# A change to a kernel

A Trainium2 kernel in raw Bass. Each change is traced through the code before it is run; then its result is given, and at the end why.

## The inputs

From the reference program:

~~~python
kernel_name = 'mk_perceiver_d4_seqx_r2_40ef1f'
~~~

The reference program's inputs, by name, type and shape:

~~~text
x: float32 [8, 64, 512]
ctx_1024: float32 [8, 512, 512]
mask_BxSxS2_ff0: float32 [8, 64, 512]
L0_xattn_Wq: float32 [512, 512]
L0_xattn_bq: float32 [512]
L0_xattn_Wk: float32 [512, 512]
L0_xattn_bk: float32 [512]
L0_xattn_Wv: float32 [512, 512]
L0_xattn_bv: float32 [512]
L0_xattn_Wo: float32 [512, 512]
L0_xattn_bo: float32 [512]
L0_attn_w_qkv: float32 [1536, 512]
L0_attn_w_proj: float32 [512, 512]
L0_ffn_ln_scale: float32 [512]
L0_ffn_ln_bias: float32 [512]
L0_ffn_gate_w: float32 [8, 512]
L0_ffn_Wg: float32 [8, 512, 1024]
L0_ffn_Wu: float32 [8, 512, 1024]
L0_ffn_Wd: float32 [8, 1024, 512]
L0_ffn_sWg: float32 [512, 1024]
L0_ffn_sWu: float32 [512, 1024]
L0_ffn_sWd: float32 [1024, 512]
L1_xattn_Wq: float32 [512, 512]
L1_xattn_Wk: float32 [512, 512]
L1_xattn_Wv: float32 [512, 512]
L1_xattn_Wo: float32 [512, 512]
L1_xattn_pre_g: float32 [512]
L1_xattn_pre_b: float32 [512]
L1_xattn_ln_g: float32 [512]
L1_xattn_ln_b: float32 [512]
L1_attn_in_proj_W: float32 [4096, 512]
L1_attn_in_proj_b: float32 [4096]
L1_attn_conv_w: float32 [1024, 4]
L1_attn_conv_b: float32 [1024]
L1_attn_dyn_W: float32 [96, 1024]
L1_attn_dyn_b: float32 [96]
L1_attn_dt_c: float32 [32]
L1_attn_selB_W: float32 [64, 1024]
L1_attn_selC_W: float32 [64, 1024]
L1_attn_seldt_W: float32 [32, 1024]
L1_attn_beta_W: float32 [32, 1024]
L1_attn_beta_b: float32 [32]
L1_attn_rg_W: float32 [32, 1024]
L1_attn_rg_b: float32 [32]
L1_attn_ug_W: float32 [32, 1024]
L1_attn_ug_b: float32 [32]
L1_attn_Q_W: float32 [2048, 1024]
L1_attn_out_W: float32 [512, 1024]
L1_attn_D: float32 [1024]
L1_attn_rms_w: float32 [512]
L1_attn_gn_w: float32 [1024]
L1_attn_gn_b: float32 [1024]
L1_ffn_gate_W: float32 [512, 4]
L1_ffn_gate_b: float32 [4]
L1_ffn_W1: float32 [4, 512, 512]
L1_ffn_b1: float32 [4, 512]
L1_ffn_g1: float32 [4, 512]
L1_ffn_be1: float32 [4, 512]
L1_ffn_W2: float32 [4, 512, 512]
L1_ffn_b2: float32 [4, 512]
L1_ffn_g2: float32 [4, 512]
L1_ffn_be2: float32 [4, 512]
L2_xattn_Wq: float32 [512, 512]
L2_xattn_bq: float32 [512]
L2_xattn_Wk: float32 [512, 512]
L2_xattn_bk: float32 [512]
L2_xattn_Wv: float32 [512, 512]
L2_xattn_bv: float32 [512]
L2_attn_ln1_g: float32 [2, 512]
L2_attn_ln1_b: float32 [2, 512]
L2_attn_wq: float32 [2, 512, 512]
L2_attn_bq: float32 [2, 512]
L2_attn_wk: float32 [2, 512, 512]
L2_attn_bk: float32 [2, 512]
L2_attn_wv: float32 [2, 512, 512]
L2_attn_bv: float32 [2, 512]
L2_attn_wo: float32 [2, 512, 512]
L2_attn_bo: float32 [2, 512]
L2_attn_ln2_g: float32 [2, 512]
L2_attn_ln2_b: float32 [2, 512]
L2_attn_w1: float32 [2, 512, 2048]
L2_attn_b1: float32 [2, 2048]
L2_attn_w2: float32 [2, 2048, 512]
L2_attn_b2: float32 [2, 512]
L2_attn_lnf_g: float32 [512]
L2_attn_lnf_b: float32 [512]
L2_ffn_Wg: float32 [512, 8]
L2_ffn_W1: float32 [8, 512, 2048]
L2_ffn_W2: float32 [8, 2048, 512]
L3_xattn_Wq: float32 [512, 512]
L3_xattn_bq: float32 [512]
L3_xattn_Wk: float32 [512, 512]
L3_xattn_bk: float32 [512]
L3_xattn_Wv: float32 [512, 512]
L3_xattn_bv: float32 [512]
L3_xattn_Wo: float32 [512, 512]
L3_xattn_bo: float32 [512]
L3_attn_Wq: float32 [512, 512]
L3_attn_bq: float32 [512]
L3_attn_Wk: float32 [512, 512]
L3_attn_bk: float32 [512]
L3_attn_Wv: float32 [512, 512]
L3_attn_bv: float32 [512]
L3_attn_Wo: float32 [512, 512]
L3_attn_bo: float32 [512]
L3_attn_W1: float32 [512, 2048]
L3_attn_b1: float32 [2048]
L3_attn_W2: float32 [2048, 512]
L3_attn_b2: float32 [512]
L3_attn_g1: float32 [512]
L3_attn_beta1: float32 [512]
L3_attn_g2: float32 [512]
L3_attn_beta2: float32 [512]
L3_ffn_gate_w: float32 [32, 512]
L3_ffn_gate_b: float32 [32]
L3_ffn_w1: float32 [32, 513, 2048]
L3_ffn_w2: float32 [32, 2049, 512]
~~~

## The kernel

This version passes the check below. Parts that the changes do not touch are left out, as marked.

~~~python
from contextlib import ExitStack, contextmanager
import numpy as np
import concourse.bass as bass
from concourse import mybir
F32 = mybir.dt.float32
ACT = mybir.ActivationFunctionType
ALU = mybir.AluOpType
X = mybir.AxisListType.X
P = 128
B, S, D = 8, 64, 512
N = B * S
T = N // P
C = D // P
# ... lines 14 to 19 left out
        self.sem, self.made, self.base = sem, 0, 0
    def up(self, n=1):
        self.made += n * Signal.times
        return self.sem, n
    def at(self, n):
        return self.sem, self.base + n
# ... lines 26 to 49 left out
        self.yT = self.sb("normed_features", [P, C, N])
        self.ident = self.sb("identity", [P, P])
        self.ones = self.sb("ones_rows", [P, P])
# ... lines 53 to 59 left out
        self.ps = ctx.enter_context(nc.psum_tensor("banks", [P, 8, 512], F32))
# ... lines 61 to 63 left out
    def local(self, **shapes):
        with ExitStack() as s:
            self.count += 1
            yield [s.enter_context(self.nc.sbuf_tensor(f"{n}_{self.count}", sh, F32)) for n, sh in shapes.items()]
# ... lines 68 to 95 left out
    made, x_landed, filled = m.sig("constants_made"), m.sig("x_landed"), m.fresh("slots_filled")
# ... lines 97 to 115 left out
        for dst, src in pairs:
# ... lines 117 to 122 left out
def normalise(m, dst, src, eps, rms=False, dstT=None, scale=None, bias=None, ahead=None, vectors=None):
    summed, ready, rooted = m.sig("moments_step"), m.sig("variance_ready"), m.sig("rstd_ready")
    normed, turned = m.sig("tile_normed"), m.sig("turned")
# ... lines 126 to 191 left out
    product, taken_a, taken_v = m.sig("features_product"), m.sig("features_taken_act"), m.sig("features_taken_dve")
# ... lines 193 to 240 left out
def linear_tokens(m, dst, srcT, w, buf, kchunks, brow=None, add=None, sent=None, ahead=None):
    landed, product = m.sig("weights_landed_0"), m.sig("tokens_product")
    with m.block() as block:
        there = (sent.sem, sent.made) if sent else landed.at(16)
        @block.sync
        def _(sp):
            if not sent:
                sp.dma_start(buf[:], w).then_inc(*landed.up(16))
            start_loads(sp, ahead)
        @block.tensor
        def _(pe):
            pe.wait_ge(*there)
            for t in range(T):
                for k in range(kchunks):
                    ins = pe.matmul(m.ps[:, t, :], srcT[:, k, t * P:(t + 1) * P], buf[:, k, :],
                                    start=(k == 0), stop=(k == kchunks - 1))
                ins.then_inc(*product.up())
        @block.vector
        def _(dve):
            step = Chain(dve, m.sig("tokens_step"))
            if brow is not None and add is not None:
                dve.wait_ge(*there)
                for t in range(T):
                    ins = dve.tensor_tensor(dst[:, t, :], add[:, t, :], brow[:, t, :] if brow is m.y else brow, ALU.add)
                step(ins)
            for t in range(T):
                dve.wait_ge(*product.at(t + 1))
                if add is not None:
                    dve.tensor_tensor(dst[:, t, :], m.ps[:, t, :], (add if brow is None else dst)[:, t, :], ALU.add)
                elif brow is not None:
                    dve.tensor_tensor(dst[:, t, :], m.ps[:, t, :], brow, ALU.add)
                else:
                    dve.tensor_copy(dst[:, t, :], m.ps[:, t, :])
# ... lines 274 to 281 left out
def cross_attention(m, oT, qT, hd, scale, wkb, wvb, ctxT, kbias=None, vbias=None, mask=None, clip=None, knorm=None,
                    ahead=None):
    J = D // hd // 2
    G = P // hd
    R = 4
# ... lines 287 to 293 left out
    projected, k_taken, v_taken, q_spread = s("kv_projected"), s("k_taken"), s("v_taken"), s("q_spread")
    scored, max_ready, exp_done, inverted, scaled = s("scored"), s("max_ready"), s("probs_exp"), s("sum_inverted"), s("probs_scaled")
    turned, turned_taken, attended, o_taken = s("probs_turned"), s("probs_turned_taken"), s("attended"), s("attended_taken")
# ... lines 297 to 301 left out
    with m.local(kT=[P, 2, C, SK], v=[P, 2, KC, D], qs=[P, 2, C, S],
# ... lines 303 to 306 left out
        ps = m.ps
# ... lines 308 to 385 left out
            def scores(par, g):
                for r in range(G):
                    rows = slice(hd * r, hd * r + hd)
                    for half in range(2):
                        c = 2 * g + half
                        ins = pe.matmul(ps[S * half:S * half + S, 2 + r, :], qs[rows, par, c, :], kT[rows, par, c, :],
                                        start=True, stop=True)
                ins.then_inc(*scored.up())
# ... lines 394 to 405 left out
            def attend(b, par, g):
                pe.wait_ge(*turned_taken.at(TBN + J * b + G * g + G))
                if g == 0:
                    pe.wait_ge(*v_taken.at(KC * b + KC))
                    pe.wait_ge(*o_taken.at(b + 1))
                for half in range(2):
                    c = 2 * g + half
                    for k in range(KC):
                        for r in range(G):
                            rows = slice(hd * r, hd * r + hd)
                            ins = pe.matmul(ps[rows, 6, c * S:(c + 1) * S], v[:, par, k, c * P + hd * r:c * P + hd * r + hd],
                                            prT[:, G * g + r, k, S * half:S * half + S],
                                            start=(k == 0), stop=(k == KC - 1))
                ins.then_inc(*attended.up())
# ... lines 420 to 447 left out
            def spread(b, par, first=False):
                if not first:
                    act.wait_ge(*scored.at(2 * b - 1))
                act.activation(qs[:, par, :, :], qT[:].rearrange("p c (b n) -> p b c n", b=B)[:, b, :, :], ACT.Copy)\
                   .then_inc(*q_spread.up())
# ... lines 453 to 462 left out
            def power(b, par, j):
                act.wait_ge(*max_ready.at(J * b + j + 1))
                src = sc[:, j % 2, :] if pre else ps[:, 2 + j % G, :]
                act.activation(pr[:, j % R, :], src, ACT.Exp, bias=col[:, par, j, 1:2],
                               scale=1.0 if mask is not None else scale,
                               accum_out=col[:, par, j, 2:3]).then_inc(*exp_done.up())
# ... lines 469 to 505 left out
        def _(dve):
# ... lines 507 to 521 left out
            def row_max(b, par, j, step, first=False):
                dve.wait_ge(*scored.at(2 * b + j // G + 1))
                src = ps[:, 2 + j % G, :]
# ... lines 525 to 531 left out
                if pre:
                    src = sc[:, j % 2, :]
# ... lines 534 to 536 left out
            def invert(b, par, j):
                dve.wait_ge(*exp_done.at(J * b + j + 1))
                dve.reciprocal(col[:, par, j, 3:4], col[:, par, j, 2:3]).then_inc(*inverted.up())
            def take_v(b, par, r):
                dve.wait_ge(*projected.at(UN * b + C + r + 1))
                if vbias is None:
                    dve.tensor_copy(v[:, par, r, :], ps[:, r % 2, :]).then_inc(*v_taken.up())
                else:
                    dve.tensor_tensor(v[:, par, r, :], ps[:, r % 2, :], vbias, ALU.add).then_inc(*v_taken.up())
# ... lines 546 to 557 left out
            def body(b, par, last, step):
                end = last and par == 1
                for j in range(J):
                    dve.wait_ge(*turned.at(J * b + j + 1))
                    dve.tensor_copy(prT[:, j % RP, :, :], ps[:, TB[j % 2], :].rearrange("p (k n) -> p k n", k=KC))\
                       .then_inc(*turned_taken.up())
# ... lines 564 to 569 left out
                    if not end:
                        for u in range(U * j, U * j + U):
                            if u >= C:
                                take_v(b + 1, 1 - par, u - C)
                    if j + 2 < J:
                        invert(b, par, j + 2)
                    elif not end:
                        invert(b + 1, 1 - par, j + 2 - J)
                dve.wait_ge(*attended.at(2 * b + 2))
                ins = dve.tensor_copy(oT[:].rearrange("p c (b n) -> p b c n", b=B)[:, b, :, :],
# ... lines 580 to 725 stand in the diff
    with m.local(qT=[P, C, N], oT=[P, C, N], w=[P, C, D], bv=[P, D], bo=[P, D], b=[P, 2, C],
                 wkb=[P, C, D], wvb=[P, C, D], ctxT=[P, 2, C, SK]) as (qT, oT, w, bv, bo, b, wkb, wvb, ctxT):
        normalise(m, m.y, m.x, 1e-5, dstT=m.yT, ahead=(
            vectors, (w[:], d["L0_xattn_Wq"]), (b[:, 0, :], d["L0_xattn_bq"]), (b[:, 1, :], d["L0_xattn_bk"]),
            (bv[:], d["L0_xattn_bv"].partition_broadcast(P)), (bo[:], d["L0_xattn_bo"].partition_broadcast(P))))
        linear_features(m, [(qT, None, w, m.yT, b[:, 0, :], ACT.Identity)], sent=vectors,
                        ahead=first_loads(m, wkb, wvb, ctxT, d["L0_xattn_Wk"], d["L0_xattn_Wv"]))
        cross_attention(m, oT, qT, 32, 32 ** -0.5, wkb, wvb, ctxT, b[:, 1, :], bv[:],
                        mask=d["mask"], ahead=(out_sent, (w[:], d["L0_xattn_Wo"])))
        linear_tokens(m, m.x, oT, None, w, C, bo[:], m.x, sent=out_sent)
# ... lines 736 to 750 stand in the diff
    with m.local(qT=[P, C, N], oT=[P, C, N], w=[P, C, D], bv=[P, D], bo=[P, D], b=[P, 2, C],
                 wkb=[P, C, D], wvb=[P, C, D], ctxT=[P, 2, C, SK]) as (qT, oT, w, bv, bo, b, wkb, wvb, ctxT):
        normalise(m, m.y, m.x, 1e-5, dstT=m.yT, ahead=(
            vectors, (w[:], d["L3_xattn_Wq"]), (b[:, 0, :], d["L3_xattn_bq"]), (b[:, 1, :], d["L3_xattn_bk"]),
            (bv[:], d["L3_xattn_bv"].partition_broadcast(P)), (bo[:], d["L3_xattn_bo"].partition_broadcast(P))))
        linear_features(m, [(qT, None, w, m.yT, b[:, 0, :], ACT.Identity)], sent=vectors,
                        ahead=first_loads(m, wkb, wvb, ctxT, d["L3_xattn_Wk"], d["L3_xattn_Wv"]))
        cross_attention(m, oT, qT, 32, 32 ** -0.5, wkb, wvb, ctxT, b[:, 1, :], bv[:],
                        ahead=(out_sent, (w[:], d["L3_xattn_Wo"])))
        linear_tokens(m, m.x, oT, None, w, C, bo[:], m.x, sent=out_sent)
def gate_scores(m, weights, srcT, E, brow=None, sent=None, ahead=None):
    scored = m.sig("gate_scored")
    with m.block() as block:
        send(block, ahead)
        @block.tensor
        def _(pe):
            pe.wait_ge(sent.sem, sent.made)
# ... lines 768 to 773 left out
            ins.then_inc(*scored.up())
def route(m, w, E, k, before, normal, eps=0.0, renormal=True):
    step_s, centred, powered = m.sig("route_step"), m.sig("route_centred"), m.sig("route_exp")
    with m.local(sc=[P, T, E], one=[P, T], cmp=[P, T, E, E], eq=[P, T, E, E], sel=[P, T, E]) as \
            (sc, one, cmp, eq, sel), m.block() as block:
        @block.scalar
        def _(act):
            act.wait_ge(*centred.at(1))
            act.activation(sc[:], sc[:], ACT.Exp).then_inc(*powered.up())
        @block.vector
        def _(dve):
            step = Chain(dve, step_s)
            wide = lambda a: a.unsqueeze(2).to_broadcast([P, T, E])
            step(dve.tensor_copy(sc[:], m.ps[:, 0, 0:T * E].rearrange("p (t e) -> p t e", t=T)))
            step(dve.tensor_reduce(one[:], sc[:], X, ALU.max))
            dve.tensor_tensor(sc[:], sc[:], wide(one[:]), ALU.subtract).then_inc(*centred.up())
            dve.wait_ge(*powered.at(1))
# ... lines 791 to 809 left out
def L0_ffn(m):
    d, E, F = m.d, 8, 1024
    FC = F // P
    H, HALF = 64, 512
# ... lines 814 to 817 left out
    R = 8
    s = m.sig
    vectors = s("gate_vectors")
    landed = [s(f"unit_landed{r}") for r in range(R)]
    made, centred, powered, step_s = s("sort_constants"), s("route_centred"), s("route_exp"), s("route_step")
    var_ready, rooted, scored = s("gate_var"), s("gate_rstd"), s("gate_scored")
# ... lines 824 to 829 left out
    turned, act_took, dve_took = s("slot_h_turned"), s("slot_hT_act"), s("slot_hT_dve")
    down_done, o_taken, back = s("slot_down"), s("slot_o_taken"), [m.fresh(f"rows_back{t}") for t in range(T)]
# ... lines 832 to 853 left out
    with m.local(ring=[P, R, C * F], gw=[P, C, E], gws=[P, 2, C, E], ln=[P, 2, C], before=[P, E, E], place=[P, E]) as \
            (ring, gw, gws, ln, before, place):
        def rows_of(u, k):
            return ring[:, u % R, :].rearrange("p (k f) -> p k f", k=k)
        def pairs_of(u):
            name, slot = units[u]
            if name == "up":
                part = ring[:, u % R, :].rearrange("p (two k f) -> p two k f", two=2, k=C)
                cols = slice(HALF * slot, HALF * slot + HALF)
# ... lines 863 to 874 left out
        with m.local(hs=[P, FC, N], xt=[P, 2, D], xT=[P, 2, C, P], sg=[P, 2, HALF], h=[P, F], hT=[P, FC, P], o=[P, 2, D],
                     w=[P, T, E], sc=[P, T, E], sel=[P, T, E], pos=[P, T, E], tmp=[P, T, E], one=[P, T],
                     cmp=[P, T, E, E], eq=[P, T, E, E], tri=[P, P], full=[P, P], nb=[P, 5, E], least=[P, 2, T],
                     share=[P, 2, T], marks=[1, 2 * E], idf=[1, 2 * E]) as \
# ... lines 879 to 1190 left out
    vectors, out_sent = m.sig("vectors_and_Wq"), m.sig("Wo_sent")
    with m.local(qT=[P, C, N], oT=[P, C, N], w=[P, C, D], pre=[P, 2, C], ln=[P, 2, C], rows=[P, 2, D],
                 wkb=[P, C, D], wvb=[P, C, D], ctxT=[P, 2, C, SK]) as (qT, oT, w, pre, ln, rows, wkb, wvb, ctxT):
# ... lines 1194 to 1205 left out
        product, gelu_done, step_s = m.sig("tokens_product"), m.sig("gelu_done"), m.sig("gelu_step")
# ... lines 1207 to 1230 left out
    turned = m.sig("turned")
# ... lines 1232 to 1246 left out
    vectors, first_sent = s("gate_vectors"), s("first_expert_sent")
    w1_landed, w2_landed = s("e1_landed"), s("e2_landed")
    first, second, var_ready, rooted = s("e_first"), s("e_second"), s("e_var"), s("e_rstd")
    hidden, normed, turned, relued, step_s = s("e_hidden_normed"), s("e_normed"), s("e_turned"), s("e_relu"), s("e_step")
    with m.local(w=[P, T, E], gw=[P, C, E], gb=[1, E], before=[P, E, E], w1=[P, C, D], w2=[P, C, D], h=[P, T, D],
                 o=[P, T, D], hT=[P, C, N], b1=[P, E, D], b2=[P, E, D], g1=[P, E, C], be1=[P, E, C], g2=[P, E, D],
                 be2=[P, E, D]) as (w, gw, gb, before, w1, w2, h, o, hT, b1, b2, g1, be1, g2, be2):
# ... lines 1254 to 1360 left out
def L2_xattn(m):
    d = m.d
    scale = (D / 16) ** 0.5
    s = m.sig
    ctxt_landed, ctx_landed = [s("pair_ctxT_landed0"), s("pair_ctxT_landed1")], [s("pair_ctx_landed0"), s("pair_ctx_landed1")]
    scored, max_ready, powered, scaled = s("pair_scored"), s("pair_max_ready"), s("pair_exp"), s("pair_scaled")
    turned, taken, attended, o_taken, step_s = s("pair_turned"), s("pair_turned_taken"), s("pair_attended"), s("pair_attended_taken"), s("pair_step")
    biased, o_turned = s("pair_bias_scored"), s("pair_output_turned")
    with m.local(qT=[P, C, N], q2T=[P, C, N], w=[P, C, D], w2=[P, C, D], b=[P, 2, C], bv=[P, D],
# ... lines 1370 to 1373 left out
        vectors, k_sent = s("vectors_and_Wq"), s("Wk_sent")
# ... lines 1375 to 1381 left out
        with m.local(pr=[P, 2, SK], prT=[P, 2, KC, P], o=[P, 2, D],
# ... lines 1383 to 1393 left out
            def _(pe):
# ... lines 1395 to 1399 left out
                def scores(t):
                    pe.wait_ge(*ctxt_landed[t % 2].at(16 * (t // 2)))
                    if t >= 2:
                        pe.wait_ge(*powered.at(t - 1))
                    for c in range(C):
                        for half in range(2):
                            ins = pe.matmul(ps[64 * half:64 * half + 64, t % 2, :],
                                            q2T[:, c, t * P + 64 * half:t * P + 64 * half + 64],
                                            ctxT[:, t % 2, half, c, :], start=(c == 0), stop=(c == C - 1))
                    ins.then_inc(*scored.up())
                def turn_probs(t):
                    pe.wait_ge(*powered.at(t + 1))
                    if t >= 2:
                        pe.wait_ge(*taken.at(t - 1))
                    for k in range(KC):
                        ins = pe.transpose(ps[:, 2 + t % 2, k * P:(k + 1) * P], pr[:, t % 2, k * P:(k + 1) * P],
                                           m.ident[:])
                    ins.then_inc(*turned.up())
                def attend(t):
                    pe.wait_ge(*ctx_landed[t % 2].at(16 * (t // 2)))
                    pe.wait_ge(*taken.at(t + 1))
                    if t >= 2:
                        pe.wait_ge(*scaled.at(t - 1))
                    for k in range(KC):
                        for half in range(2):
                            ins = pe.matmul(ps[64 * half:64 * half + 64, 4 + t % 2, :],
                                            prT[:, t % 2, k, 64 * half:64 * half + 64], ctx[:, t % 2, half, k, :],
                                            start=(k == 0), stop=(k == KC - 1))
                    ins.then_inc(*attended.up())
                def turn_output(t):
                    pe.wait_ge(*scaled.at(t + 1))
                    if t >= 1:
                        pe.wait_ge(*o_taken.at(t))
                    for c in range(C):
                        ins = pe.transpose(ps[:, 6, c * P:(c + 1) * P], o[:, t % 2, c * P:(c + 1) * P], m.ident[:])
                    ins.then_inc(*o_turned.up())
# ... lines 1436 to 1446 left out
            def _(act):
                def power(t):
                    act.wait_ge(*max_ready.at(t + 1))
                    if t >= 2:
                        act.wait_ge(*turned.at(t - 1))
                    act.activation(pr[:, t % 2, :], ps[:, t % 2, :], ACT.Exp, bias=col[:, t, 2:3], scale=scale,
                                   accum_out=col[:, t, 3:4]).then_inc(*powered.up())
                def take_output(t):
                    act.wait_ge(*o_turned.at(t + 1))
                    act.activation(m.yT[:, :, t * P:(t + 1) * P], ps[:, 6, :].rearrange("p (c n) -> p c n", c=C),
                                   ACT.Copy).then_inc(*o_taken.up())
# ... lines 1458 to 1466 left out
            def _(dve):
                step = Chain(dve, step_s)
                def row_max(t):
                    dve.wait_ge(*scored.at(t + 1))
# ... lines 1471 to 1474 left out
                def take_probs(t):
                    dve.wait_ge(*turned.at(t + 1))
                    dve.tensor_copy(prT[:, t % 2, :, :], ps[:, 2 + t % 2, :].rearrange("p (k n) -> p k n", k=KC))\
                       .then_inc(*taken.up())
                def scale_output(t):
                    step(dve.reciprocal(col[:, t, 4:5], col[:, t, 3:4]))
                    dve.wait_ge(*attended.at(t + 1))
                    if t >= 2:
                        dve.wait_ge(*o_turned.at(t - 1))
# ... lines 1484 to 1489 left out
                for t in range(T):
                    take_probs(t)
                    if t + 2 < T:
                        row_max(t + 2)
                    scale_output(t)
        linear_tokens(m, m.x, m.yT, None, w, C, bv[:], m.x, sent=vectors)
def transformer_layer(m, z, n, ln1, wq, bq, wk, bk, wv, bv, wo, bo, ln2, w1, b1, w2, b2, act, allowed=None, rope=None):
    d = m.d
    FF = 2048
    q_sent, v_sent, out_sent, ffn_sent = m.sig("Wq_sent"), m.sig("Wv_sent"), m.sig("Wo_sent"), m.sig("ffn_weights_sent")
# ... lines 1500 to 1508 stand in the diff
                (wqo[:], d[wq]), (bvr[:], d[bv].partition_broadcast(P)), (bor[:], d[bo].partition_broadcast(P)),
                *([(bound[:], d[allowed])] if allowed else []),
                *([(perm[:], d["rope_turn"]), (trig[:], d["rope_trig"])] if rope else [])))
# ... lines 1512 to 1526 stand in the diff
    turned, sin_s, cos_s = m.sig("pairs_turned"), m.sig("sin_multiplied"), m.sig("cos_multiplied")
    with m.local(tmp=[P, 2 * C, N]) as (tmp,), m.block() as block:
        over = lambda a: a.unsqueeze(1).to_broadcast([P, B, S])
        part = lambda n: (qT, kT)[n // C][:, n % C, :].rearrange("p (b s) -> p b s", b=B)
        by_batch = lambda a: a.rearrange("p (b s) -> p b s", b=B)
        @block.tensor
        def _(pe):
            for n in range(2 * C):
                pe.matmul(m.ps[:, n, :], perm[:], (qT, kT)[n // C][:, n % C, :], start=True, stop=True)\
                  .then_inc(*turned.up())
        @block.gpsimd
        def _(pool):
            for n in range(2 * C):
                pool.wait_ge(*turned.at(n + 1))
                pool.tensor_tensor(part(n), part(n), over(trig[:, 0, :]), ALU.mult).then_inc(*cos_s.up())
        @block.vector
        def _(dve):
            for n in range(2 * C):
                dve.wait_ge(*turned.at(n + 1))
# ... lines 1546 to 1551 left out
def L2_attn(m):
    normalise(m, m.y, m.x, 1e-5)
    with m.local(n=[P, T, D]) as (n,):
        for i in range(2):
            g = lambda a: f"L2_attn_{a}_{i}"
            transformer_layer(m, m.y, n, (g("ln1_g"), g("ln1_b")), g("wq"), g("bq"), g("wk"), g("bk"), g("wv"), g("bv"),
                              g("wo"), g("bo"), (g("ln2_g"), g("ln2_b")), g("w1"), g("b1"), g("w2"), g("b2"), ACT.Gelu,
                              allowed="strided")
        with m.local(rows=[P, 2, D]) as (rows,):
# ... lines 1561 to 1563 left out
            with m.block() as block:
                @block.vector
                def _(dve):
                    step = Chain(dve, scaled)
                    over = lambda a: a.unsqueeze(1).to_broadcast([P, T, D])
                    dve.wait_ge(rows_sent.sem, rows_sent.made)
# ... lines 1570 to 1575 left out
    with m.local(n=[P, T, D]) as (n,):
# ... lines 1577 to 1579 left out
def L2_ffn(m):
# ... lines 1581 to 1583 left out
    vectors = s("switch_vectors")
    w1_landed = [[s(f"switch_w1_landed{odd}{i}") for i in range(4)] for odd in range(2)]
    w2_landed = [s(f"switch_w2_landed{i}") for i in range(4)]
    with m.local(xT=[P, C, E + 1, SL], cmbT=[P, E, N], wa=[P, 2, 4, C, 512], wb=[P, 4, 4, D]) as (xT, cmbT, wa, wb):
        with m.local(w=[P, T, E], gw=[P, C, E], before=[P, E, E], earlier=[P, P], place=[P, CAP], one=[P, T, E],
# ... lines 1589 to 1597 left out
            chosen, counted, step_s, dispatched = s("chosen"), s("counted"), s("dispatch_step"), s("dispatched")
            gathered, gathered_taken, weighed, c_turned = s("gathered"), s("gathered_taken"), s("weighed"), s("combine_turned")
            zeroed, c_taken = s("dispatch_zeroed"), s("combine_turned_taken")
# ... lines 1601 to 1662 left out
        up_done, gelu_done, turned, mine_ready = s("switch_up"), s("switch_gelu"), s("switch_turned"), s("switch_mine_ready")
        taken = [s("switch_turned_taken_dve"), s("switch_turned_taken_act")]
        down_done, o_taken, combined, cleared = s("switch_down"), s("switch_o_taken"), s("switch_combined"), s("switch_cleared")
        HALF = 64
        with m.local(mine=[P, 2, C, SL], cm=[P, 2, N], hq=[P, 2, 512], hT=[P, 2, 512], o=[P, 2, D]) as \
# ... lines 1668 to 1764 left out
    vectors = s("last_vectors")
    with m.local(kept=[E, B, S], mT=[P, C, E + 1, B], oT=[P, C, B, E], b1c=[P, E, FC], b2c=[P, E, C],
                 wa=[P, 2, Q, F], wb=[P, 2, Q, Q, D], fold=[P, B], gw=[P, C, E], gb=[E, 1]) as \
# ... lines 1768 to 1775 left out
        scored, centred, powered, step_s = s("gate_scored"), s("route_centred"), s("route_exp"), s("route_step")
        kept_ready, k_turned, kt_taken, merged, merged_taken = s("kept_ready"), s("kept_turned"), s("kept_turned_taken"), s("merged"), s("merged_taken")
        with m.local(sc=[E, B, S], left=[E, B, S], top=[E, B, 8], one=[E, B], keptT=[P, T, E]) as \
# ... lines 1779 to 1842 left out
        biased, h_ready, parts_copied, summed, o_taken = s("last_biased"), s("last_h_ready"), s("last_parts_copied"), s("last_summed"), s("last_o_taken")
        mine_ready, zeroed = s("last_mine_ready"), s("last_zeroed")
        with m.local(hq=[P, 512], pre=[P, FC, B], h=[P, FC, B4], part=[P, D],
                     mine=[P, 2, C, B4]) as (hq, pre, h, part, mine):
# ... lines 1847 to 1924 left out
        o_turned, o_copied, given = s("experts_turned"), s("experts_turned_taken"), s("given_back")
        with m.local(o=[E, B, D]) as (o,), m.block() as block:
# ... lines 1927 to 1954 left out
    with m.local(pairs=[P, 6, NC, N], va=[P, NC, N], u=[P, NC, N], W=[P, NC, 512], vecs=[P, 8, NC], convw=[P, NC, 4],
                 inb=[P, 4 * NC], rmsw=[P, C]) as (pairs, va, u, W, vecs, convw, inb, rmsw):
# ... lines 1957 to 1959 left out
        out_sent = s("out_weights_sent")
        vectors, k_sent, small_sent = s("vectors_and_V"), s("K0_sent"), s("small_sent")
# ... lines 1962 to 1969 left out
        small = SmallParts(pairs, W)
# ... lines 1971 to 1977 left out
        with m.local(quantT=[P, 2, N], qw=[P, 2, NC, P], mean=[P, P]) as (quantT, qw, mean):
# ... lines 1979 to 1984 left out
        linear_tokens(m, m.x, va, None, W, NC, m.y, m.x, sent=out_sent)
def convolution(m, u, v, w, vecs):
    NC = 8
    done, step_s = m.sig("convolved"), m.sig("conv_step")
# ... lines 1989 to 2006 left out
class SmallParts:
    def __init__(self, pairs, W):
        H, NC = 32, 8
# ... lines 2010 to 2199 left out
def L1_scan(m, pairs, q, u, qw):
    NC = 8
    CB = NC * B
# ... lines 2203 to 2294 left out
def L1_gate_and_norm(m, y, u, z, squares, zw, mean, z_landed, vecs, inb, ahead):
    NC, CB = 8, 8 * B
# ... lines 2297 to 2381 left out
def _lay_out(inputs):
# ... lines 2383 to 2452 left out
    NC, H = 8, 32
# ... lines 2454 to 2461 left out
    L = "L1_attn_"
# ... lines 2463 to 2474 left out
    Q = np.stack([g["L1_attn_Q_W"][0::2], g["L1_attn_Q_W"][1::2]])
# ... lines 2476 to 2503 left out
~~~

## The check

Each version is built for the chip and then run in the instruction-level simulator with its race detector on. The run must end, and the outputs must be finite and agree with the reference within bounds. A version can fail by a data race, a semaphore race, a deadlock, NaN or inf, wrong values, a read of memory that it has not written, or a refusal by the build. The simulator fills memory that was never written with NaN and refuses most reads of bytes that still belong to an earlier tile.

## Change 1, to the kernel above

~~~diff
--- before.py
+++ after.py
@@ -580,146 +580,247 @@
                                       ps[:, 6, 0:C * S].rearrange("p (c n) -> p c n", c=C))
                 ins.then_inc(*o_taken.up())
             run(dve, body, 2 * ((2 if pre else 1) * J + (2 if knorm else 0)))
-def self_attention(m, oT, qT, kT, v, scale, clip=None, bound=None, custom=False, ahead=None):
-    H, hd, R = 16, 32, 4
+def attention(m, z, qT, kT, wv, wo, v_sent, out_sent, scale, vrow=None, orow=None, clip=None, bound=None, custom=False,
+              ahead=None):
+    H, hd, R, H2 = 16, 32, 4, 8
+    W = hd if custom else hd + 1
     s = m.sig
-    scored, scores_taken, step_s = s("self_scored"), s("self_scores_taken"), s("self_step")
-    centred, powered, inverted, zeroed = s("self_centred"), s("self_exp"), s("self_sum_inverted"), s("self_zeroed")
-    probs_ready = s("self_probs_ready")
-    turned, turned_taken = s("self_turned"), s("self_turned_taken")
-    attended, o_taken = s("self_attended"), s("self_attended_taken")
-    with m.local(sc=[P, 3, H, S], bd=[P, 2, H, P], prT=[P, 2, H, P], col=[P, 3, 3, H]) as (sc, bd, prT, col), \
+    scored, scores_taken, centred, powered = s("self_scored"), s("self_scores_taken"), s("self_centred"), s("self_exp")
+    v_done, v_taken, v_ready = s("self_values"), s("self_values_taken"), s("self_value_extras")
+    turned, turned_taken, attended, normed = s("self_turned"), s("self_turned_taken"), s("self_attended"), s("self_normed")
+    o_turned, o_taken, product, added, step_s = s("self_o_turned"), s("self_o_taken"), s("self_product"), s("self_added"), s("self_step")
+    with m.local(sc=[P, 2, H, S], prT=[P, 2, H2, P], v=[P, B, H2, W], o=[P, 2, D], oT=[P, 2, C, P], col=[P, T, 4, H],
+                 vbias=[P, H2, hd], edge=[P, S], mix=[P, D]) as (sc, prT, v, o, oT, col, vbias, edge, mix), \
             m.block() as block:
         ps = m.ps
         send(block, ahead)
+        parity = lambda a: a.rearrange("p (i q n) -> p q i n", q=2, n=hd)
         @block.gpsimd
         def _(pool):
-            pool.memset(bd[:], 0.0).then_inc(*zeroed.up())
+            if not custom:
+                pool.memset(v[:, :, :, hd:hd + 1], 1.0).then_inc(*v_ready.up())
+            if vrow is not None:
+                pool.wait_ge(v_sent.sem, v_sent.made)
+                for q in range(2):
+                    rows = slice(64 * q, 64 * q + 64)
+                    pool.tensor_copy(vbias[rows], parity(vrow)[rows, q]).then_inc(*v_ready.up())
         @block.tensor
         def _(pe):
             def scores(t):
-                if t >= 1:
-                    pe.wait_ge(*scores_taken.at(2 * t))
-                for h in range(H):
-                    rows = slice(hd * (h % R), hd * (h % R) + hd)
-                    ins = pe.matmul(ps[:, h % R, (h // R) * P:(h // R) * P + P],
-                                    qT[rows, h // R, t * P:(t + 1) * P], kT[rows, h // R, t * P:(t + 1) * P],
-                                    start=True, stop=True)
+                if t:
+                    pe.wait_ge(*scores_taken.at(t))
+                for c in range(R):
+                    for side in range(2):
+                        cols = slice(t * P + S * side, t * P + S * side + S)
+                        for r in range(R):
+                            rows = slice(hd * r, hd * r + hd)
+                            ins = pe.matmul(ps[S * side:S * side + S, r, c * S:(c + 1) * S], qT[rows, c, cols], kT[rows, c, cols],
+                                            start=True, stop=True)
                 ins.then_inc(*scored.up())
-            def turn_probs(t):
-                pe.wait_ge(*probs_ready.at(t + 1))
-                for g in range(R):
-                    n = R * t + g
-                    if n >= 2:
-                        pe.wait_ge(*turned_taken.at(n - 1))
-                    for k in range(R):
-                        ins = pe.transpose(ps[:, 4 + g % 2, k * P:(k + 1) * P], bd[:, t % 2, R * g + k, :], m.ident[:])
-                    ins.then_inc(*turned.up())
+            def values(t):
+                for i in range(2):
+                    b = 2 * t + i
+                    for k in range(C):
+                        for q in range(2):
+                            ins = pe.matmul(ps[64 * q:64 * q + 64, 4 + t, 256 * i:256 * i + 256], m.yT[:, k, b * S:(b + 1) * S],
+                                            parity(wv[:, k, :])[:, q], start=(k == 0), stop=(k == C - 1))
+                ins.then_inc(*v_done.up())
+            def turn_probs(t, g):
+                if g == 0:
+                    pe.wait_ge(*powered.at(t + 1))
+                if t == 0 and g == 0:
+                    pe.wait_ge(*v_taken.at(1))
+                else:
+                    pe.wait_ge(*turned_taken.at(2 * t + g))
+                for i in range(R):
+                    pair = sc[:, t % 2, 8 * g + 2 * i:8 * g + 2 * i + 2, :].rearrange("p h n -> p (h n)")
+                    ins = pe.transpose(ps[:, 4, i * P:(i + 1) * P], pair, m.ident[:])
+                ins.then_inc(*turned.up())
             def attend(t):
-                pe.wait_ge(*turned_taken.at(R * t + R))
-                if t >= 1:
-                    pe.wait_ge(*o_taken.at(t))
-                for n in range(H):
-                    r, c = n // R, n % R
-                    h = R * c + r
-                    ins = pe.matmul(ps[hd * r:hd * r + hd, 6, c * P:(c + 1) * P], v[:, t, hd * h:hd * h + hd],
-                                    prT[:, t % 2, n, :], start=True, stop=True)
+                pe.wait_ge(*turned_taken.at(2 * t + 2))
+                if t:
+                    pe.wait_ge(*normed.at(t))
+                else:
+                    pe.wait_ge(*v_taken.at(T))
+                    if not custom:
+                        pe.wait_ge(*v_ready.at(1))
+                for i in range(H2):
+                    for side in range(2):
+                        for q in range(2):
+                            keys = slice(64 * q, 64 * q + 64)
+                            ins = pe.matmul(ps[S * side:S * side + S, 5 + q, W * i:W * i + W],
+                                            prT[keys, t % 2, i, S * side:S * side + S], v[keys, 2 * t + side, i, :],
+                                            start=True, stop=True)
+                if custom:
+                    for side in range(2):
+                        for q in range(2):
+                            keys = slice(64 * q, 64 * q + 64)
+                            ins = pe.matmul(ps[S * side:S * side + S, 5 + q, 256:512], m.ones[keys, 0:S],
+                                            v[keys, 2 * t + side, :, :].rearrange("p i n -> p (i n)"), start=True, stop=True)
                 ins.then_inc(*attended.up())
+            def turn_output(t):
+                pe.wait_ge(*normed.at(t + 1))
+                if t:
+                    pe.wait_ge(*added.at(t))
+                for c in range(C):
+                    ins = pe.transpose(ps[:, 7, c * P:(c + 1) * P], o[:, t % 2, c * P:(c + 1) * P], m.ident[:])
+                ins.then_inc(*o_turned.up())
+            def project(t):
+                pe.wait_ge(*o_taken.at(t + 1))
+                if t == 0:
+                    pe.wait_ge(out_sent.sem, out_sent.made)
+                for k in range(C):
+                    ins = pe.matmul(ps[:, 7, :], oT[:, t % 2, k, :], wo[:, k, :], start=(k == 0), stop=(k == C - 1))
+                ins.then_inc(*product.up())
             scores(0)
+            pe.wait_ge(v_sent.sem, v_sent.made)
+            values(0)
+            values(1)
             scores(1)
-            for t in range(T):
-                turn_probs(t)
-                if t + 2 < T:
-                    scores(t + 2)
-                    attend(t)
-            attend(T - 2)
-            attend(T - 1)
+            values(2)
+            turn_probs(0, 0)
+            values(3)
+            turn_probs(0, 1)
+            scores(2)
+            attend(0)
+            for t in range(T - 1):
+                turn_probs(t + 1, 0)
+                turn_output(t)
+                turn_probs(t + 1, 1)
+                project(t)
+                if t + 3 < T:
+                    scores(t + 3)
+                attend(t + 1)
+            turn_output(T - 1)
+            project(T - 1)
         @block.scalar
         def _(act):
-            def take_scores(t):
-                act.wait_ge(*scored.at(t + 1))
-                if t >= 3:
-                    act.wait_ge(*probs_ready.at(t - 2))
-                for half in range(2):
-                    rows = slice(64 * half, 64 * half + 64)
-                    src = ps[rows, 0:R, :].rearrange("p r (c n) -> p r c n", c=R)[:, :, :, 64 * half:64 * half + 64]
-                    act.activation(sc[rows, t % 3, :, :].rearrange("p (r c) n -> p r c n", r=R), src, ACT.Copy,
-                                   scale=scale).then_inc(*scores_taken.up())
             def power(t):
                 act.wait_ge(*centred.at(t + 1))
-                act.activation(sc[:, t % 3, :, :], sc[:, t % 3, :, :], ACT.Exp).then_inc(*powered.up())
-            def take_turned(t):
-                for g in range(R):
-                    act.wait_ge(*turned.at(R * t + g + 1))
-                    if g == 0 and t >= 2:
-                        act.wait_ge(*attended.at(t - 1))
-                    act.activation(prT[:, t % 2, R * g:R * g + R, :].rearrange("p g n -> p (g n)"), ps[:, 4 + g % 2, :],
-                                   ACT.Copy).then_inc(*turned_taken.up())
-            take_scores(0)
+                act.activation(sc[:, t % 2, :, :], sc[:, t % 2, :, :], ACT.Exp, scale=scale).then_inc(*powered.up())
+            def take_turned(t, g):
+                act.wait_ge(*turned.at(2 * t + g + 1))
+                if g == 0 and t >= 2:
+                    act.wait_ge(*attended.at(t - 1))
+                act.activation(prT[:, t % 2, R * g:R * g + R, :].rearrange("p g n -> p (g n)"), ps[:, 4, :], ACT.Copy)\
+                   .then_inc(*turned_taken.up())
+            def take_output(t):
+                act.wait_ge(*o_turned.at(t + 1))
+                if t >= 2:
+                    act.wait_ge(*product.at(t - 1))
+                act.activation(oT[:, t % 2, :, :].rearrange("p c n -> p (c n)"), ps[:, 7, :], ACT.Copy).then_inc(*o_taken.up())
             power(0)
-            for t in range(T):
-                if t + 1 < T:
-                    take_scores(t + 1)
-                take_turned(t)
-                if t + 1 < T:
-                    power(t + 1)
+            power(1)
+            take_turned(0, 0)
+            take_turned(0, 1)
+            power(2)
+            for t in range(T - 1):
+                take_turned(t + 1, 0)
+                take_output(t)
+                take_turned(t + 1, 1)
+                if t + 3 < T:
+                    power(t + 3)
+            take_output(T - 1)
         @block.vector
         def _(dve):
             step = Chain(dve, step_s)
-            def wide(a):
-                return a.unsqueeze(2).to_broadcast([P, H, S])
-            def rows_of(a):
-                return a.unsqueeze(1).to_broadcast([P, H, S])
+            heads = lambda a: a.rearrange("p (c r) n -> p r c n", r=R)
+            cells = lambda a: a.rearrange("p (c r) -> p r c", r=R)
             def centre(t):
-                w = sc[:, t % 3, :, :]
-                dve.wait_ge(*scores_taken.at(2 * t + 2))
-                if clip is not None:
-                    step(dve.scalar_tensor_tensor(w, w, -clip, rows_of(bound), ALU.max, ALU.min))
-                elif bound is not None:
-                    step(dve.tensor_tensor(w, w, rows_of(bound), ALU.min))
-                step(dve.tensor_reduce(col[:, t % 3, 0, :], w, X, ALU.max))
-                dve.tensor_tensor(w, w, wide(col[:, t % 3, 0, :]), ALU.subtract).then_inc(*centred.up())
-            def finish(t):
-                w = sc[:, t % 3, :, :]
+                w = sc[:, t % 2, :, :]
+                raw = ps[:, 0:R, 0:R * S].rearrange("p r (c n) -> p r c n", n=S)
+                top = col[:, t, 0, :]
+                dve.wait_ge(*scored.at(t + 1))
+                if t >= 2:
+                    dve.wait_ge(*turned.at(2 * t - 2))
+                if bound is None:
+                    step(dve.tensor_reduce(cells(top), raw, X, ALU.max))
+                    ins = dve.tensor_tensor(heads(w), raw, cells(top).unsqueeze(3).to_broadcast([P, R, R, S]), ALU.subtract)
+                    ins.then_inc(*scores_taken.up())
+                    dve.wait_ge(*scores_taken.at(t + 1))
+                    dve.sem_inc(*centred.up())
+                    return
+                for c in range(R):
+                    own = heads(w)[:, :, c, :]
+                    limit = edge[:].unsqueeze(1).to_broadcast([P, R, S])
+                    if clip is not None:
+                        ins = dve.scalar_tensor_tensor(own, raw[:, :, c, :], -clip / scale, limit, ALU.max, ALU.min)
+                    else:
+                        ins = dve.tensor_tensor(own, raw[:, :, c, :], limit, ALU.min)
+                ins.then_inc(*scores_taken.up())
+                dve.wait_ge(*scores_taken.at(t + 1))
+                step(dve.tensor_reduce(top, w, X, ALU.max))
+                dve.tensor_tensor(w, w, top.unsqueeze(2).to_broadcast([P, H, S]), ALU.subtract).then_inc(*centred.up())
+            def take_values(t):
+                dve.wait_ge(*v_done.at(t + 1))
+                dst = v[:, 2 * t:2 * t + 2, :, 0:hd]
+                src = ps[:, 4 + t, :].rearrange("p (b i n) -> p b i n", b=2, n=hd)
+                if vrow is None:
+                    dve.tensor_copy(dst, src).then_inc(*v_taken.up())
+                else:
+                    if t == 0:
+                        dve.wait_ge(*v_ready.at(2 if custom else 3))
+                    dve.tensor_tensor(dst, src, vbias[:].unsqueeze(1).to_broadcast([P, 2, H2, hd]), ALU.add)\
+                       .then_inc(*v_taken.up())
+            def add_up(t):
+                if not custom:
+                    return
+                total, small = col[:, t, 0, :], col[:, t, 1, :]
                 dve.wait_ge(*powered.at(t + 1))
-                step(dve.tensor_reduce(col[:, t % 3, 1, :], w, X, ALU.add))
+                step(dve.tensor_reduce(total.rearrange("p (q i) -> p i q", q=2),
+                                       sc[:, t % 2, :, :].rearrange("p (i q) n -> p i q n", q=2), X, ALU.add))
+                step(dve.tensor_scalar(small, total, 1e-6, 1e-8, ALU.add, ALU.mult))
+                step(dve.scalar_tensor_tensor(col[:, t, 2, :], small, float(S), total, ALU.mult, ALU.add))
+                step(dve.reciprocal(col[:, t, 3, :], col[:, t, 2, :]))
+            def normalise_output(t):
+                raw = ps[:, 5:7, 0:H2 * W].rearrange("p q (i n) -> p q i n", n=W)
+                dst = parity(o[:, t % 2, :])
+                inverse = col[:, t, 3, :].rearrange("p (q i) -> p q i", q=2)
+                spread = lambda a: a.unsqueeze(3).to_broadcast([P, 2, H2, hd])
                 if custom:
-                    step(dve.tensor_scalar(col[:, t % 3, 1, :], col[:, t % 3, 1, :], 1e-6, None, ALU.add))
-                if custom:
-                    step(dve.reciprocal(col[:, t % 3, 2, :], col[:, t % 3, 1, :]))
-                    step(dve.tensor_tensor(w, w, wide(col[:, t % 3, 2, :]), ALU.mult))
-                    step(dve.tensor_reduce(col[:, t % 3, 1, :], w, X, ALU.add))
-                    step(dve.tensor_scalar(col[:, t % 3, 1, :], col[:, t % 3, 1, :], S * 1e-8, None, ALU.add))
-                    dve.reciprocal(col[:, t % 3, 2, :], col[:, t % 3, 1, :]).then_inc(*inverted.up())
-                else:
-                    dve.reciprocal(col[:, t % 3, 2, :], col[:, t % 3, 1, :]).then_inc(*inverted.up())
-                dve.wait_ge(*inverted.at(t + 1))
+                    small = col[:, t, 1, :]
+                    dve.wait_ge(*attended.at(t + 1))
+                    part = parity(mix[:])
+                    step(dve.tensor_tensor(part, ps[:, 5:7, 256:512].rearrange("p q (i n) -> p q i n", n=hd),
+                                           spread(small.rearrange("p (q i) -> p q i", q=2)), ALU.mult))
+                    step(dve.tensor_tensor(part, part, raw, ALU.add))
+                    if t >= 2:
+                        dve.wait_ge(*o_turned.at(t - 1))
+                    dve.tensor_tensor(dst, part, spread(inverse), ALU.mult).then_inc(*normed.up())
+                    return
+                dve.wait_ge(*attended.at(t + 1))
+                step(dve.reciprocal(inverse, raw[:, :, :, hd]))
                 if t >= 2:
-                    dve.wait_ge(*turned.at(R * t - R))
-                if t == 0:
-                    dve.wait_ge(*zeroed.at(1))
-                for half in range(2):
-                    rows = slice(64 * half, 64 * half + 64)
-                    dst, src = bd[rows, t % 2, :, 64 * half:64 * half + 64], sc[rows, t % 3, :, :]
-                    inverse = col[rows, t % 3, 2, :].unsqueeze(2).to_broadcast([64, H, S])
-                    if custom:
-                        ins = dve.scalar_tensor_tensor(dst, src, 1e-8, inverse, ALU.add, ALU.mult)
-                    else:
-                        ins = dve.tensor_tensor(dst, src, inverse, ALU.mult)
-                ins.then_inc(*probs_ready.up())
-            def take_output(t):
-                dve.wait_ge(*attended.at(t + 1))
-                dve.tensor_copy(oT[:, :, t * P:(t + 1) * P],
-                                ps[:, 6, :].rearrange("p (c n) -> p c n", c=C)).then_inc(*o_taken.up())
+                    dve.wait_ge(*o_turned.at(t - 1))
+                dve.tensor_tensor(dst, raw[:, :, :, 0:hd], spread(inverse), ALU.mult).then_inc(*normed.up())
+            def add(t):
+                dve.wait_ge(*product.at(t + 1))
+                dve.tensor_tensor(z[:, t, :], ps[:, 7, :], z[:, t, :], ALU.add).then_inc(*added.up())
+            if bound is not None:
+                step(dve.tensor_scalar(edge[:], bound, 1.0 / scale, None, ALU.mult) if clip is not None else
+                     dve.tensor_copy(edge[:], bound))
             centre(0)
-            finish(0)
-            for t in range(T):
-                if t + 1 < T:
-                    centre(t + 1)
-                    finish(t + 1)
-                if t >= 1:
-                    take_output(t - 1)
-            take_output(T - 1)
+            take_values(0)
+            take_values(1)
+            centre(1)
+            take_values(2)
+            take_values(3)
+            if orow is not None:
+                dve.wait_ge(out_sent.sem, out_sent.made)
+                for t in range(T):
+                    ins = dve.tensor_tensor(z[:, t, :], z[:, t, :], orow, ALU.add)
+                step(ins)
+            add_up(0)
+            centre(2)
+            normalise_output(0)
+            add(0)
+            add_up(1)
+            centre(3)
+            for t in range(1, T):
+                if t >= 2:
+                    add_up(t)
+                normalise_output(t)
+                add(t)
 def L0_xattn(m):
     d = m.d
     vectors, out_sent = m.sig("vectors_and_Wq"), m.sig("Wo_sent")
@@ -736,15 +837,14 @@
 def L0_attn(m):
     d = m.d
     q_sent, v_sent, out_sent = m.sig("Wq_and_masks_sent"), m.sig("Wv_sent"), m.sig("Wo_sent")
-    with m.local(qT=[P, C, N], kT=[P, C, N], v=[P, T, D], w=[P, C, D], w2=[P, C, D], w3=[P, C, D],
-                 bound=[P, S]) as (qT, kT, v, w, w2, w3, bound):
+    with m.local(qT=[P, C, N], kT=[P, C, N], w=[P, C, D], w2=[P, C, D], w3=[P, C, D],
+                 bound=[P, S]) as (qT, kT, w, w2, w3, bound):
         normalise(m, m.y, m.x, 1e-5, dstT=m.yT, ahead=(q_sent, (w[:], d["L0_attn_w_q"]), (bound[:], d["causal"])))
         linear_features(m, [(qT, None, w, m.yT, None, ACT.Identity),
                             (kT, d["L0_attn_w_k"], w2, m.yT, None, ACT.Identity)], sent=q_sent,
                         ahead=(v_sent, (w3[:], d["L0_attn_w_v"])))
-        linear_tokens(m, v, m.yT, None, w3, C, sent=v_sent, ahead=(out_sent, (w[:], d["L0_attn_w_proj"])))
-        self_attention(m, m.yT, qT, kT, v, 32 ** -0.5, 100.0, bound[:], custom=True)
-        linear_tokens(m, m.x, m.yT, None, w, C, add=m.x, sent=out_sent)
+        attention(m, m.x, qT, kT, w3, w, v_sent, out_sent, 32 ** -0.5, clip=100.0, bound=bound[:], custom=True,
+                  ahead=(out_sent, (w[:], d["L0_attn_w_proj"])))
 def L3_xattn(m):
     d = m.d
     vectors, out_sent = m.sig("vectors_and_Wq"), m.sig("Wo_sent")
@@ -1500,9 +1600,9 @@
     second_sent = m.sig("ffn_second_sent")
     with m.local(wa=[P, C, FF], wb=[P, FF // P, D], cols2=[P, 2, C], b1c=[P, FF // P], b2r=[P, D]) as \
             (wa, wb, cols2, b1c, b2r):
-        with m.local(qT=[P, C, N], kT=[P, C, N], v=[P, T, D], wqo=[P, C, D], wkk=[P, C, D], cols=[P, 6, C],
+        with m.local(qT=[P, C, N], kT=[P, C, N], wqo=[P, C, D], wkk=[P, C, D], cols=[P, 6, C],
                      bvr=[P, D], bor=[P, D], bound=[P, S], trig=[P, 2, S], perm=[P, P]) as \
-                (qT, kT, v, wqo, wkk, cols, bvr, bor, bound, trig, perm):
+                (qT, kT, wqo, wkk, cols, bvr, bor, bound, trig, perm):
             wvv = wb[:, 0:C, :]
             normalise(m, n, z, 1e-5, dstT=m.yT, scale=cols[:, 0, :], bias=cols[:, 1, :], vectors=q_sent, ahead=(
                 q_sent, *[(cols[:, i, :], d[a]) for i, a in enumerate((ln1[0], ln1[1], bq, bk))],
@@ -1512,15 +1612,18 @@
             linear_features(m, [(qT, None, wqo, m.yT, cols[:, 2, :], ACT.Identity),
                                 (kT, d[wk], wkk, m.yT, cols[:, 3, :], ACT.Identity)], sent=q_sent,
                             ahead=(v_sent, (wvv, d[wv])))
-            linear_tokens(m, v, m.yT, None, wvv, C, bvr[:], sent=v_sent, ahead=(out_sent, (wqo[:], d[wo])))
             if rope:
                 rotate(m, qT, kT, perm, trig)
-            ahead = (ffn_sent, (cols2[:, 0, :], d[ln2[0]]), (cols2[:, 1, :], d[ln2[1]]), (b1c[:], d[b1]),
-                     (b2r[:], d[b2].partition_broadcast(P)), (wa[:], d[w1]))
-            self_attention(m, m.yT, qT, kT, v, 32 ** -0.5, None, bound[:] if allowed else None, ahead=ahead)
-            linear_tokens(m, z, m.yT, None, wqo, C, bor[:], z, sent=out_sent, ahead=(second_sent, (wb[:], d[w2])))
+            rest = slice(C, FF // P)
+            ahead = [(out_sent, (wqo[:], d[wo])),
+                     (ffn_sent, (cols2[:, 0, :], d[ln2[0]]), (cols2[:, 1, :], d[ln2[1]]), (b1c[:], d[b1]),
+                      (b2r[:], d[b2].partition_broadcast(P)), (wa[:], d[w1])),
+                     (second_sent, (wb[:, rest], d[w2][:, rest]))]
+            attention(m, z, qT, kT, wvv, wqo, v_sent, out_sent, 32 ** -0.5, bvr[:], bor[:],
+                      bound=bound[:] if allowed else None, ahead=ahead)
         with m.local(h=[P, FF // P, N]) as (h,):
-            normalise(m, n, z, 1e-5, dstT=m.yT, scale=cols2[:, 0, :], bias=cols2[:, 1, :], vectors=ffn_sent)
+            normalise(m, n, z, 1e-5, dstT=m.yT, scale=cols2[:, 0, :], bias=cols2[:, 1, :], vectors=ffn_sent,
+                      ahead=(second_sent, (wvv, d[w2][:, 0:C])))
             linear_features(m, [(h, None, wa, m.yT, b1c, act)], sent=ffn_sent)
             linear_tokens(m, z, h, None, wb, FF // P, b2r[:], z, sent=second_sent)
 def rotate(m, qT, kT, perm, trig):
~~~

### Trace

1. Hunks in order.
- Hunk 1: `self_attention` becomes `attention`, which also does the V projection and the output projection. New tiles `sc[P,2,H,S]`, `prT[P,2,8,P]`, `v[P,B,8,W]`, `o`, `oT`, `col`, `vbias`, `edge`, `mix`. Banks: scores 0-3, values 4+t, turned probabilities 4, attend 5+q, output 7. New semaphores `v_done`, `v_taken`, `v_ready`, `normed`, `o_turned`, `product`, `added`.
- Hunk 2: `L0_attn` drops `v` and two `linear_tokens`; `w_proj` loads into `w` inside `attention`.
- Hunk 3: `transformer_layer` drops `v`.
- Hunk 4: `ahead` becomes a list of three groups; `wb` loads in two parts, `wb[:, 4:16]` during `attention` and `wvv` during the later `normalise`.

2. Constants: T=4, C=4, H2=8, W=32 (custom) or 33. Dropping `v` frees 8 KiB per partition. The old locals took 12+16+16+0.56 KiB; the new take 8+8+8.25+4+4+1+1+0.25+2, about 36.5 KiB. Space shrinks.

3. Deadlock? PE `scores(1)` needs `scores_taken` 1 from `centre(0)`, first on DVE. `turn_probs(0,0)` needs `powered` 1 and `v_taken` 1. `scores(2)` needs `centre(1)`. `centre(2)` needs `turned` 2, issued before `scores(2)`. `attend(0)` needs `v_taken` 4, given before `centre(2)`. `add(0)` needs `project(0)`, which lies behind `turn_probs(1,1)`, needing `turned_taken` 3. ACT reaches `take_turned(1,0)` after `power(2)`, which needs `centre(2)`, placed before `add(0)`. `power(3)` needs `centre(3)`, which needs `scores(3)`, issued after `project(0)`, and `turned` 4. `turn_probs(2,0)` needs `powered` 3 and `turned_taken` 4, both earlier. `turn_probs(3,0)` needs `power(3)`, done in ACT trip 0. No cycle forms.

4. Banks 0-3: head `c*R+r` writes bank r, so each row tile has its own bank. `pe.wait_ge(*scores_taken.at(t))` follows the last DVE read of `raw`. Closed.

5. Banks 4-7 under `values`: bank 4+t, group (i,q) on partitions 64q and columns 256i. The two q groups use different quadrants. The Trainium skill, "PSUM — Partial Sum Buffer", states that a first matmul clears bits and not data over bank and quadrant. Group i=1 starts after all four k of i=0 are issued, so i=0's sums stay. `turn_probs(0,0)` reuses bank 4 after `v_taken.at(1)`; `attend(0)` reuses 5 and 6 after `v_taken.at(T)`; `turn_output(0)` reuses 7 after `normed` 1, which follows `attended` 1.

6. Bank 4 later: `turn_probs(t,g)` waits `turned_taken.at(2t+g)`, the previous copy (1 for (0,1), 4 for (2,0), 7 for (3,1)). `prT[t%2]` is rewritten after `attended.at(t - 1)`. Both hold.

7. Banks 5-6: q picks both the row tile (`keys`) and the bank, so no two row tiles share one. Columns reach 8·33=264 ≤ 512; in custom mode 0:256 hold heads and 256:512 the sums of V. `attend(t)` waits `normed.at(t)`. The ones column: `v_ready.at(1)`, the memset being the first Pool increment; `take_values` waits 3 for both `vbias` copies.

8. Bank 7: transposes, ACT copy after `o_turned`, `project` after `o_taken.at(t + 1)`, DVE `add` after `product`, next transposes after `added.at(t)`. One engine at a time. `oT` and `o` reuse is closed by `product.at(t - 1)` and `o_turned.at(t - 1)`.

9. `sc` reuse. Writer `centre(t)` for t≥2 waits `turned.at(2t-2)`: 2 for t=2, 4 for t=3, the transposes of t-2, which follow `powered`. In custom mode `add_up(t-2)` also reads `sc[t%2]`, and its chain steps finish before `centre(t)` is issued (`add_up(0)` before `centre(2)`, `add_up(1)` before `centre(3)`). `add_up(2)` and `add_up(3)` wait on `powered`. `Chain` is left out; its uses suggest each `step` waits for its instruction.

10. Same-engine DVE neighbours. The Trainium skill, "VectorE: DVE Perf Modes", warns that a same-engine read after write needs a semaphore. `centre`: the four `own` writes are disjoint, and `dve.wait_ge(*scores_taken.at(t + 1))` precedes the reduce. `col[:, t, 0]` is read by the subtract, then rewritten as `total` after `powered.at(t + 1)`, which follows `centred`. `mix` is read by the last op of `normalise_output(t)` and rewritten at t+1 after `attended.at(t + 2)`, which follows `normed.at(t + 1)`. `z += orow` ends in `step(ins)`, the form of `linear_tokens`, before `add(0)`. `edge` is stepped. `bound` and `vrow` were sent under `q_sent`, waited in `linear_features`; whether block ends order this lies in left-out lines, and the old code read `bound` under the same condition.

11. `dve.sem_inc(*centred.up())` on the path with no bound: it is a sequencer increment, but it follows `dve.wait_ge(*scores_taken.at(t + 1))` on the subtract's completion. It stays ordered with earlier increments, and `power(t)` waits t+1.

12. Values. `heads(w)` gives natural head order h=4c+r. A transposed pair holds heads 2i', 2i'+1 with partitions (q, key), matching `parity(wv)[:, q]` in `v` partitions 64q. Output `parity(o)` returns column h·32+n. Non-custom: the denominator is column `hd`, copied by reciprocal into `inverse` in (q,i) order. Custom: old p2=(e/(T+1e-6)+1e-8)/(T/(T+1e-6)+64e-8) equals (e+small)/(T+64·small), with small=(T+1e-6)·1e-8; the code forms (Σe·v+small·Σv)·inverse, `total` and `small` both stored in (q,i) order. Clip: max(raw, −clip/scale), min(bound/scale), then Exp with `scale`, equal to the old form. Without clip, `bound` is applied unscaled: a masked entry ends at scale·bound, about 0.18·bound. The bound's values are left out; a large magnitude still gives exp 0, a small one would not.

13. Operand legality. Each DVE op takes at most one PSUM tensor input; `part, raw` mixes SBUF and PSUM. Pool touches SBUF only, and `vbias[rows]` copies within the same partitions from the DMA-broadcast `bvr`. The moving operand `parity(wv[:, k, :])[:, q]` is [128,8,32], 256 columns. `m.ones` is [P,P]; its fill lies in left-out lines, and rows 64-127 are needed. If only some rows were filled, that read would be unwritten.

14. Loads. `wqo` and `w` are overwritten after `linear_features` read them, in a later block. `wb[:, rest]` is disjoint from `wvv`, which is reloaded only after `attention`. `linear_tokens` waits `second_sent.made`, covering both parts. Whether `send` accepts a list of groups is left out. `v_sent.made` and `out_sent.made` are full totals, with `send` called before use.

15. Weighing. No fault is certain on the printed lines. Open risks, in order: `send` with a list or `sem_inc` refused at build, a detector objection to an unseen ordering, the unscaled `bound`, the fill of `m.ones`. The riskiest new access is bank 7, shared by values, transposes, projection, ACT and DVE, closed by `pe.wait_ge(*added.at(t))` and `o_taken.at(t + 1)`. The forecast is a pass.

Verdict before the run: it passes the check (chance of passing: 66 in 100).

### Result

The version failed with a data race.

~~~text
RaceCondition: Serialization hazard (Pool instruction with Q7 core 4 writing SBUF partitions 64-79 then Pool instruction with Q7 core 0 writing SBUF partitions 64-79): the earlier instruction is Pool instruction #112 and engine Pool is only synchronized with Pool instructions through #111 when the current instruction issues; two Q7 cores both reading, or both writing, the same 16 SBUF partitions at the same time can corrupt data and hang the Pool engine (seen on trn2 hardware). Make the Pool engine wait for the earlier instruction's completion before it issues the current one.
Earlier instruction:
I-10161 :  PL Memset out=[dt.float32@v_79_set+32:[[2112, 128], [33, 64]]] mode=Const constant=1065353216  update:S[variance_ready_8]++1
Current instruction:
I-10164 :  PL TensorCopy out=[dt.float32@vbias_79_set+16384:[[256, 64], [1, 256]]] in=[dt.float32@bvr_78_set+32800:[[512, 64], [64, 8], [1, 32]]]  update:S[variance_ready_8]++1
~~~

## Trying a fix

The message pairs two Pool instructions without a completion wait between them. `Memset` (#112) is `pool.memset(v[:, :, :, hd:hd + 1], 1.0)`: it starts at partition 0 and spans 128, so core 4 writes 64-79. `TensorCopy` is the `q = 1` trip writing `vbias[rows]`: it starts at partition 64 and spans 64, so core 0 writes 64-79. Pool is synchronized only through #111. `pool.wait_ge(v_sent.sem, v_sent.made)` covers a load, not the memset. The change set this off with the half-height copies. A repair can make Pool wait for the memset's increment, `v_ready` 1. Directly after the memset, under `if not custom`, that wait also orders both copies' increments behind the one counted by the `v_ready.at(1)` wait in `attend(0)`. The two copies touch disjoint halves; no other printed Pool code mixes start partitions.

~~~diff
--- before.py
+++ after.py
@@ -600,4 +600,5 @@
             if not custom:
                 pool.memset(v[:, :, :, hd:hd + 1], 1.0).then_inc(*v_ready.up())
+                pool.wait_ge(*v_ready.at(1))
             if vrow is not None:
                 pool.wait_ge(v_sent.sem, v_sent.made)
~~~

Pool now issues either `vbias` copy only after the memset has completed, so cores 4 and 0 cannot meet on partitions 64-79. The memset depends on nothing behind the wait, no increment is added, and the counts 1 and 3 stay right, so no deadlock arises. In custom mode neither the memset nor the wait exists. The remaining risk is a fault in the paths without `custom` that this race hid, such as the unscaled `bound`. A pass is likely. Chance of passing: 80 in 100.

The patched version passed the check.

The pass confirms that one wait after the memset satisfies the checker in the built calls, with the counts 1 and 3 intact; the patched version was not run on a chip. It cures the fault. The wait also holds back the `q = 0` copy, whose cores keep their own partitions, so that copy gives up its overlap with the memset. No part of the change is lost.

## Why change 1 failed

The rule comes from the message: where two Pool instructions have different Q7 cores both read, or both write, the same 16 partitions, the later one must wait for the earlier one's completion, even when the tiles differ. The old `pool.memset(bd[:], 0.0)` was its block's only printed Pool compute instruction, so nothing could meet it there. The Trainium skill, "GPSIMD Engine Reference", says consecutive Pool instructions are no barrier between cores.

The trace in hindsight. No step checked the three new Pool instructions against each other. Step 10, "Same-engine DVE neighbours", covered DVE only. Step 13 closed Pool on legality: "`vbias[rows]` copies within the same partitions", which is true of the operands but asks neither which Q7 cores write those partitions nor whether the memset has completed. Step 7's counts hold: `take_values(0)` waits `v_ready.at(3)`, all three increments, so `v_taken.at(T)` implies the memset in any order. But those waits stand on DVE and PE, and none orders one Pool instruction against another.

With the checker's rule the printed Pool block is a certain failure, so step 15's "No fault is certain" and its choice of bank 7 as riskiest were wrong.

The sums and semaphore counts of steps 2, 3 and 6 recount correctly. The trace named no second fault; its open risks (`send` with a list, `sem_inc`, unscaled `bound`, `m.ones`) stand unchanged in the patched version, which passes.

To carry over. When Pool instructions have different start partitions over overlapping partition ranges, work out which Q7 core serves each 16 partitions. Where two different cores would both read, or both write, the same 16 partitions, check that Pool waits for the earlier instruction's completion before it issues the later one, even where the tiles differ. The same wait is needed where one core reads what another core wrote. A wait on an unrelated DMA semaphore between them does not order the Q7 cores.
